# A change to a kernel

A Trainium2 kernel in Tile for eight cores. Each change is traced through the code before it is run; then its result is given, and at the end why.

## The reference

~~~python
import numpy as np
import jax
import jax.numpy as jnp
def _softmax(x, axis=-1):
    return jax.nn.softmax(x, axis=axis)
def _gelu(x):
    return jax.nn.gelu(x, approximate=True)
def _silu(x):
    return jax.nn.silu(x)
def _sigmoid(x):
    return jax.nn.sigmoid(x)
def _layernorm(x, axis=-1, eps=1e-05):
    m = jnp.mean(x, axis=axis, keepdims=True)
    v = jnp.var(x, axis=axis, keepdims=True)
    return (x - m) / jnp.sqrt(v + eps)
def _scatter_add(tgt, idx, src, axis=0):
    return tgt.at[idx].add(src)
def _segment_sum(src, seg, n):
    return jax.ops.segment_sum(src, seg, n)
kernel_name = 'mk_xattn_ffn_d1_seqx_r2_393e41'
def setup_float32(seed: int=0):
    np.random.seed(seed)
    _w = jnp.asarray
    def _rec_inputs():
        import jax
        import jax.numpy as jnp
        _rk = jax.random.key(0)
        x = -0.0003929 + 0.9999 * jax.random.normal(jax.random.fold_in(_rk, 1), (32, 512, 512), jnp.float32)
        _lenS = 512 - jax.random.randint(jax.random.fold_in(_rk, 7), (32,), 0, max(1, 512 // 4) + 1, jnp.int32)
        _lenS2 = 512 - jax.random.randint(jax.random.fold_in(_rk, 8), (32,), 0, max(1, 512 // 4) + 1, jnp.int32)
        _ctx_1024P = jax.random.normal(jax.random.fold_in(_rk, 11), (32, 16, 512), jnp.float32)
        _ctx_1024c = jax.random.dirichlet(jax.random.fold_in(_rk, 511), 0.3 * jnp.ones((16,), jnp.float32), (32, 512))
        _ctx_1024t = jnp.einsum('bsk,bkd->bsd', _ctx_1024c, _ctx_1024P)
        _ctx_1024t = _ctx_1024t * jax.lax.rsqrt(jnp.mean(jnp.square(_ctx_1024t)) + 1e-12) * 0.953939
        ctx_1024 = -1.52775e-05 + 0.999936 * (_ctx_1024t + 0.3 * jax.random.normal(jax.random.fold_in(_rk, 611), (32, 512, 512), jnp.float32))
        return (x, ctx_1024)
    x, ctx_1024 = _rec_inputs()
    def _L0_xattn_setup():
        import jax, jax.numpy as jnp
        import numpy as np
        DIM = 512
        key = jax.random.key(0)
        k1, k2, k3, k4 = jax.random.split(key, 4)
        decoder_states = jax.random.normal(k1, (32, 256, DIM), dtype=jnp.float32)
        encoder_states = jax.random.normal(k2, (32, 512, DIM), dtype=jnp.float32)
        bound = 1.0 / np.sqrt(2 * DIM)
        mlp_weight = jax.random.uniform(k3, (1, 2 * DIM), minval=-bound, maxval=bound, dtype=jnp.float32)
        mlp_bias = jax.random.uniform(k4, (1,), minval=-bound, maxval=bound, dtype=jnp.float32)
        return {'decoder_states': decoder_states, 'encoder_states': encoder_states, 'step': 0, 'mlp_weight': mlp_weight, 'mlp_bias': mlp_bias}
    _L0_xattn_all = _L0_xattn_setup()
    _L0_xattn_in = {k: v for k, v in _L0_xattn_all.items() if k in ('mlp_weight', 'mlp_bias')}
    del _L0_xattn_all
    def _L0_ffn_setup():
        import jax, jax.numpy as jnp
        import numpy as np
        B, S, H, E = (2, 4096, 512, 8)
        SCALE = 0.5
        key = jax.random.key(0)
        k1, k2 = jax.random.split(key)
        x = jax.random.normal(k1, (B, S, H), dtype=jnp.float32)
        gate_w = jax.random.normal(k2, (E, H), dtype=jnp.float32) * 0.02
        coeff = SCALE * (1.0 + 0.05 * jnp.arange(E, dtype=jnp.float32))
        expert_w = coeff[:, None, None] * jnp.eye(H, dtype=jnp.float32)
        return {'x': x, 'gate_w': gate_w, 'expert_w': expert_w}
    _L0_ffn_all = _L0_ffn_setup()
    _L0_ffn_in = {k: v for k, v in _L0_ffn_all.items() if k in ('gate_w', 'expert_w')}
    del _L0_ffn_all
    return {'x': x, 'ctx_1024': ctx_1024, 'L0_xattn_mlp_weight': _L0_xattn_in['mlp_weight'], 'L0_xattn_mlp_bias': _L0_xattn_in['mlp_bias'], 'L0_ffn_gate_w': _L0_ffn_in['gate_w'], 'L0_ffn_expert_w': _L0_ffn_in['expert_w']}
def reference_float32(x, ctx_1024, L0_xattn_mlp_weight, L0_xattn_mlp_bias, L0_ffn_gate_w, L0_ffn_expert_w):
    import jax
    import jax.numpy as jnp
    def _L0_xattn_ref(decoder_states, encoder_states, step, mlp_weight, mlp_bias):
        import jax, jax.numpy as jnp
        import numpy as np
        DIM = 512
        w = mlp_weight[0]
        w_enc, w_dec = (w[:DIM], w[DIM:])
        enc_proj = encoder_states @ w_enc
        dec_proj = decoder_states @ w_dec
        attn = dec_proj[:, :, None] + enc_proj[:, None, :] + mlp_bias[0]
        return attn
    def _L0_ffn_ref(x, gate_w, expert_w):
        import jax, jax.numpy as jnp
        import numpy as np
        B, S, H, E = (2, 4096, 512, 8)
        SCALE = 0.5
        scores = jnp.einsum('bsh,eh->bse', x, gate_w)
        chosen = jnp.argmax(scores, axis=-1)
        onehot = jax.nn.one_hot(chosen, gate_w.shape[0], dtype=x.dtype)
        expert_out = jnp.einsum('bsh,efh->bsef', x, expert_w)
        return x + jnp.einsum('bsef,bse->bsf', expert_out, onehot)
    x = x + _L0_xattn_ref(_layernorm(x, axis=-1), ctx_1024, 0, L0_xattn_mlp_weight, L0_xattn_mlp_bias)
    x = x + _L0_ffn_ref(_layernorm(x, axis=-1), L0_ffn_gate_w, L0_ffn_expert_w)
    return x
_drawn_inputs = setup_float32
def setup_float32(seed=0):
    import zlib
    import numpy as np
    out = dict(_drawn_inputs(seed))
    spreads = {}
    factors = {}
    for name, (base, spread) in spreads.items():
        noise = np.random.default_rng([zlib.crc32(name.encode()), seed]).standard_normal(out[name].shape)
        drawn = base * np.exp(spread * noise) if base else spread * noise
        out[name] = jnp.asarray(drawn.astype(out[name].dtype))
    for name, factor in factors.items():
        out[name] = (out[name] * factor).astype(out[name].dtype)
    return out
def setup_inputs():
    return {k: jnp.asarray(v).astype(jnp.bfloat16) for k, v in setup_float32(0).items()}
def reference(**inputs):
    out = reference_float32(**{k: v.astype(jnp.float32) for k, v in inputs.items()})
    return jax.tree.map(lambda v: v.astype(jnp.bfloat16), out)
~~~

## The kernel

This version passes the check below.

~~~python
import concourse.bass as bass
import concourse.tile as tile
from concourse import mybir
from concourse.libnrt import logical_to_physical_core_id, get_dma_mask_from_physical, PhysicalAddress
ALU = mybir.AluOpType
AF = mybir.ActivationFunctionType
AX = mybir.AxisListType
def input_shard_spec():
    s = (("core_a", "core_b", "hbm"), None, None)
    return {"x": s, "ctx_1024": s}
NB = 4
def route(arm):
    base = arm.logical - arm.logical % 8
    dst = logical_to_physical_core_id(base, arm.node_id_4, trn_type="TRN2")
    mask = get_dma_mask_from_physical(arm.pa.phys, dst)
    return PhysicalAddress.from_phys(dst).pnc, arm.pa.rid, mask
def kernel(tc, ins, outs):
    nc = tc.nc
    bf = mybir.dt.bfloat16
    f32 = mybir.dt.float32
    x, ctx = ins["x"], ins["ctx_1024"]
    gw, ew = ins["L0_ffn_gate_w"], ins["L0_ffn_expert_w"]
    mw, mb = ins["L0_xattn_mlp_weight"], ins["L0_xattn_mlp_bias"]
    out = outs[0]
    ET = mybir.EngineType
    with tc.sbuf_pool(name="sb", bufs=1) as sb, tc.sbuf_pool(name="wk", bufs=2) as wk:
        recv = [sb.tile([128, 7, 4 * 512], bf, name=f"recv{j}") for j in range(2)]
        mine = [sb.tile([128, 4, 512], bf, name=f"mine{j}") for j in range(NB)]
        ident = sb.tile([128, 128], bf, name="ident")
        nc.gpsimd.memset(ident[:], 0.0)
        nc.gpsimd.affine_select(out=ident[:], in_=ident[:], compare_op=ALU.not_equal, fill=1.0, base=0, pattern=[[-1, 128]], channel_multiplier=1)
        ones = sb.tile([128, 128], bf, name="ones")
        nc.vector.memset(ones[:], 1.0)
        eps = sb.tile([128, 1], f32, name="eps")
        nc.vector.memset(eps[:], 1e-5)
        wenc = sb.tile([128, 512], bf, name="wenc")
        wdec = sb.tile([128, 512], bf, name="wdec")
        bias = sb.tile([128, 1], bf, name="bias")
        nc.scalar.dma_start(out=wenc[:], in_=mw[0:1, 0:512].broadcast_to([128, 512]))
        nc.scalar.dma_start(out=wdec[:], in_=mw[0:1, 512:1024].broadcast_to([128, 512]))
        nc.scalar.dma_start(out=bias[:], in_=mb.rearrange("(a b) -> a b", a=1).broadcast_to([128, 1]))
        g9 = sb.tile([9, 512], bf, name="g9")
        nc.scalar.dma_start(out=g9[0:8, :], in_=gw[:, :])
        nc.scalar.dma_start(out=g9[8:9, :], in_=mw[0:1, 512:1024])
        wsum = sb.tile([128, 1], f32, name="wsum")
        nc.vector.reduce_sum(out=wsum[:], in_=wdec[:], axis=AX.X)
        wp = sb.tile([128, 512], bf, name="wp")
        wm = sb.tile([128, 1], f32, name="wm")
        nc.vector.tensor_scalar(out=wm[:], in0=wsum[:], scalar1=-1.0 / 512, scalar2=None, op0=ALU.mult)
        nc.vector.tensor_scalar(out=wp[:], in0=wdec[:], scalar1=wm[:], scalar2=None, op0=ALU.add)
        WT = sb.tile([128, 8, 4, 512], bf, name="WT")
        gT = sb.tile([128, 4, 9], bf, name="gT")
        wp_T = None
        xts, cts = [], []
        for b in range(NB):
            xt = sb.tile([128, 4, 512], bf, name=f"xt{b}")
            xts.append(xt)
        nc.sync.dma_start(out=xts[0][:], in_=x[0].rearrange("(p r) h -> p r h", r=4))
        recv_all = recv
        with tc.psum_pool(name="ptr", bufs=2) as ptr, tc.psum_pool(name="pz", bufs=3) as pz, tc.psum_pool(name="psm", bufs=1) as psm:
            wpg = sb.tile([1, 512], bf, name="wpg")
            gp = ptr.tile([128, 4, 128], bf, name="tp")
            for c in range(4):
                nc.tensor.transpose(gp[:, c, 0:9], g9[0:9, 128 * c:128 * c + 128], ident[0:9, 0:9])
            nc.vector.tensor_copy(out=gT[:], in_=gp[:, :, 0:9])
            nc.vector.tensor_scalar(out=gT[:, :, 8:9], in0=gT[:, :, 8:9], scalar1=wm[:], scalar2=None, op0=ALU.add)
            for e in range(8):
                wl = wk.tile([128, 4, 512], bf, name="wl")
                nc.scalar.dma_start(out=wl[:], in_=ew[e].rearrange("(c p) h -> p c h", p=128))
                for hc in range(4):
                    tp = ptr.tile([128, 4, 128], bf, name="tp")
                    for fc in range(4):
                        nc.tensor.transpose(tp[:, fc, :], wl[:, fc, 128 * hc:128 * hc + 128], ident[:])
                    if hc % 2 == 0:
                        nc.vector.tensor_copy(out=WT[:, e, hc, :], in_=tp[:].rearrange("p a b -> p (a b)"))
                    else:
                        nc.scalar.copy(out=WT[:, e, hc, :], in_=tp[:].rearrange("p a b -> p (a b)"))
            for b in range(NB):
                xt = xts[b]
                if b:
                    nc.sync.dma_start(out=xt[:], in_=x[b].rearrange("(p r) h -> p r h", r=4))
                ct = wk.tile([128, 4, 512], bf, name="ct")
                nc.sync.dma_start(out=ct[:], in_=ctx[b].rearrange("(r p) h -> p r h", p=128))
                prod = wk.tile([128, 4, 512], bf, name="prod")
                nc.vector.tensor_tensor(out=prod[:], in0=ct[:], in1=wenc[:].unsqueeze(1).broadcast_to([128, 4, 512]), op=ALU.mult)
                ep = pz.tile([128, 512], f32, name="z")
                for r in range(4):
                    for hc in range(4):
                        nc.tensor.matmul(out=ep[:, 128 * r:128 * r + 128], lhsT=prod[:, r, 128 * hc:128 * hc + 128], rhs=ident[:], start=(hc == 0), stop=(hc == 3))
                es = wk.tile([128, 512], bf, name="es")
                nc.scalar.copy(out=es[:], in_=ep[:])
                eb = pz.tile([128, 512], f32, name="z")
                nc.tensor.matmul(out=eb[:], lhsT=ones[:], rhs=es[:], start=True, stop=True)
                E = wk.tile([128, 512], bf, name="E")
                esum = wk.tile([128, 2], f32, name="esum")
                nc.scalar.activation(out=E[:], in_=eb[:], func=AF.Copy, accum_out=esum[:, 0:1])
                junk = wk.tile([128, 512], bf, name="junk")
                nc.vector.scalar_tensor_tensor(out=junk[:], in0=E[:], scalar=1.0, in1=wp[:], op0=ALU.mult, op1=ALU.mult, accum_out=esum[:, 1:2])
                u = wk.tile([128, 4, 512], bf, name="u")
                n = wk.tile([128, 4, 512], bf, name="n")
                v = wk.tile([128, 4, 512], f32, name="v")
                nT = wk.tile([128, 4, 512], bf, name="nT")
                st = wk.tile([128, 4, 6], f32, name="st")
                mv = wk.tile([128, 4, 2], f32, name="mv")
                sx = wk.tile([128, 4], f32, name="sx")
                for r in range(4):
                    nc.vector.tensor_tensor(out=u[:, r], in0=xt[:, r], in1=E[:], op=ALU.add)
                    nc.vector.bn_stats(out=st[:, r], in_=u[:, r])
                    nc.vector.bn_aggr(out=mv[:, r], in_=st[:, r])
                    j2 = wk.tile([128, 512], bf, name="j2")
                    nc.scalar.activation(out=j2[:], in_=xt[:, r], func=AF.Square, accum_out=sx[:, r:r + 1])
                mu, var = mv[:, :, 0], mv[:, :, 1]
                rstd = wk.tile([128, 4], f32, name="rstd")
                std = wk.tile([128, 4], f32, name="std")
                nc.scalar.activation(out=std[:], in_=var, func=AF.Sqrt, bias=eps[:])
                nc.vector.reciprocal(out=rstd[:], in_=std[:])
                mx = wk.tile([128, 4], f32, name="mx")
                em = wk.tile([128, 1], f32, name="em")
                nc.vector.tensor_scalar(out=em[:], in0=esum[:, 0:1], scalar1=1.0 / 512, scalar2=None, op0=ALU.mult)
                nc.vector.tensor_scalar(out=mx[:], in0=mu, scalar1=em[:], scalar2=None, op0=ALU.subtract)
                m2 = wk.tile([128, 4], f32, name="m2")
                nc.vector.tensor_tensor(out=m2[:], in0=mx[:], in1=mx[:], op=ALU.mult)
                vx = wk.tile([128, 4], f32, name="vx")
                nc.vector.scalar_tensor_tensor(out=vx[:], in0=sx[:], scalar=1.0 / 512, in1=m2[:], op0=ALU.mult, op1=ALU.subtract)
                rx = wk.tile([128, 4], f32, name="rx")
                nc.scalar.activation(out=rx[:], in_=vx[:], func=AF.Sqrt, bias=eps[:])
                nc.vector.reciprocal(out=rx[:], in_=rx[:])
                sc = psm.tile([128, 4, 16], f32, name="sc")
                for r in range(4):
                    nc.vector.tensor_scalar(out=n[:, r], in0=u[:, r], scalar1=mv[:, r, 0:1], scalar2=rstd[:, r:r + 1], op0=ALU.subtract, op1=ALU.mult)
                    tp = ptr.tile([128, 4, 128], bf, name="tp")
                    for hc in range(4):
                        nc.tensor.transpose(tp[:, hc, :], n[:, r, 128 * hc:128 * hc + 128], ident[:])
                    nc.vector.tensor_copy(out=nT[:, :, 128 * r:128 * r + 128], in_=tp[:])
                    for hc in range(4):
                        nc.tensor.matmul(out=sc[:, r, 0:9], lhsT=nT[:, hc, 128 * r:128 * r + 128], rhs=gT[:, hc, :], start=(hc == 0), stop=(hc == 3))
                c0 = wk.tile([128, 4], f32, name="c0")
                nc.vector.tensor_tensor(out=c0[:], in0=sc[:, :, 8], in1=std[:], op=ALU.mult)
                nc.vector.tensor_scalar(out=c0[:], in0=c0[:], scalar1=esum[:, 1:2], scalar2=None, op0=ALU.subtract)
                nc.vector.tensor_tensor(out=c0[:], in0=c0[:], in1=rx[:], op=ALU.mult)
                c1 = wk.tile([128, 4], f32, name="c1")
                nc.vector.tensor_tensor(out=c1[:], in0=mu, in1=rstd[:], op=ALU.mult)
                nc.vector.tensor_tensor(out=c0[:], in0=c0[:], in1=c1[:], op=ALU.subtract)
                bi = wk.tile([128, 1], f32, name="bi")
                nc.vector.tensor_copy(out=bi[:], in_=bias[:])
                nc.vector.tensor_scalar(out=c0[:], in0=c0[:], scalar1=bi[:], scalar2=None, op0=ALU.add)
                r1 = wk.tile([128, 4], f32, name="r1")
                nc.vector.tensor_scalar(out=r1[:], in0=rstd[:], scalar1=1.0, scalar2=None, op0=ALU.add)
                mxs = wk.tile([128, 4], f32, name="mxs")
                nc.vector.reduce_max(out=mxs[:], in_=sc[:, :, 0:8], axis=AX.X)
                key = wk.tile([128, 4, 8], f32, name="key")
                nc.vector.tensor_tensor(out=key[:], in0=sc[:, :, 0:8], in1=mxs[:].unsqueeze(2).broadcast_to([128, 4, 8]), op=ALU.is_ge)
                wt8 = wk.tile([128, 8], f32, name="wt8")
                for e in range(8):
                    nc.gpsimd.memset(wt8[:, e:e + 1], 8.0 - e)
                nc.vector.tensor_tensor(out=key[:], in0=key[:], in1=wt8[:].unsqueeze(1).broadcast_to([128, 4, 8]), op=ALU.mult)
                nc.vector.reduce_max(out=mxs[:], in_=key[:], axis=AX.X)
                oh = wk.tile([128, 4, 8], f32, name="oh")
                nc.vector.tensor_tensor(out=oh[:], in0=key[:], in1=mxs[:].unsqueeze(2).broadcast_to([128, 4, 8]), op=ALU.is_equal)
                for r in range(4):
                    acc = v[:, r]
                    nc.vector.tensor_scalar(out=acc, in0=u[:, r], scalar1=r1[:, r:r + 1], scalar2=c0[:, r:r + 1], op0=ALU.mult, op1=ALU.add)
                    for e in range(8):
                        z = pz.tile([128, 512], f32, name="z")
                        for hc in range(4):
                            nc.tensor.matmul(out=z[:], lhsT=nT[:, hc, 128 * r:128 * r + 128], rhs=WT[:, e, hc, :], start=(hc == 0), stop=(hc == 3))
                        o = acc if e < 7 else mine[b][:, r]
                        nc.vector.scalar_tensor_tensor(out=o, in0=z[:], scalar=oh[:, r, e:e + 1], in1=acc, op0=ALU.mult, op1=ALU.add)
        for h in range(2):
            with tc.collective(replica_groups=[list(range(8))], shared_outs=[r[:] for r in recv], sems=2, alternate_barrier_sems=True) as cc:
                for arm in tc.SwitchCoreId([ET.Pool, ET.SP], n=256):
                    rk = arm.logical % 8
                    pid, rid, mask = route(arm)
                    if rk == 0:
                        cc.wait_entry_barrier(synchronizes=[rr[:] for rr in recv])
                        for q in range(2):
                            j = 2 * h + q
                            cc.wait_inc(cc.sems[q], 3 * 16 + 4 * 8, acquire=[recv[q][:]])
                            nc.sync.dma_start(out=out[j].rearrange("(p r) h -> p r h", p=128), in_=mine[j][:])
                            for k in range(7):
                                nc.sync.dma_start(out=out[4 * (k + 1) + j].rearrange("(p r) h -> p r h", p=128), in_=recv[q][:, k].rearrange("p (r h) -> p r h", r=4))
                    else:
                        for q in range(2):
                            j = 2 * h + q
                            cc.remote_dma(recv[q][:, rk - 1, :], mine[j][:].rearrange("p r h -> p (r h)"), remote_sem=cc.sems[q], pid=pid, routing_id=rid, dma_engine_mask=mask)
~~~

## The check

Each version is built for the chip and then run in the instruction-level simulator with its race detector on. The run must end, and the outputs must be finite and agree with the reference within bounds. A version can fail by a data race, a semaphore race, a deadlock, NaN or inf, wrong values, a read of memory that it has not written, or a refusal by the build. The simulator fills memory that was never written with NaN and refuses most reads of bytes that still belong to an earlier tile. Tile gives a tile its slot at its first write; tiles of one tag take their slots in the order in which the code first writes them, while other ready work may be reordered; a deadlock over slots is found when the kernel is built.

## Change 1, to the kernel above

~~~diff
--- before.py
+++ after.py
@@ -5,10 +5,15 @@
 ALU = mybir.AluOpType
 AF = mybir.ActivationFunctionType
 AX = mybir.AxisListType
+NB = 4
+NSTAT = 8
+NOVER = 7
+NU = NSTAT + NOVER
+NS = 64 * NU
+BIG = 12582912.0
 def input_shard_spec():
     s = (("core_a", "core_b", "hbm"), None, None)
     return {"x": s, "ctx_1024": s}
-NB = 4
 def route(arm):
     base = arm.logical - arm.logical % 8
     dst = logical_to_physical_core_id(base, arm.node_id_4, trn_type="TRN2")
@@ -18,168 +23,302 @@
     nc = tc.nc
     bf = mybir.dt.bfloat16
     f32 = mybir.dt.float32
+    i32 = mybir.dt.int32
+    u32 = mybir.dt.uint32
+    u16 = mybir.dt.uint16
+    ET = mybir.EngineType
     x, ctx = ins["x"], ins["ctx_1024"]
     gw, ew = ins["L0_ffn_gate_w"], ins["L0_ffn_expert_w"]
     mw, mb = ins["L0_xattn_mlp_weight"], ins["L0_xattn_mlp_bias"]
     out = outs[0]
-    ET = mybir.EngineType
-    with tc.sbuf_pool(name="sb", bufs=1) as sb, tc.sbuf_pool(name="wk", bufs=2) as wk:
+    V, S, G, T = nc.vector, nc.scalar, nc.gpsimd, nc.tensor
+    def words(ap):
+        return ap.rearrange("p a b -> p (a b)").bitcast(u32)
+    with tc.sbuf_pool(name="sb", bufs=1) as sb, tc.sbuf_pool(name="wk", bufs=2) as wk, tc.sbuf_pool(name="wo", bufs=5) as wop, \
+            tc.psum_pool(name="ptr", bufs=2) as ptr, tc.psum_pool(name="pz", bufs=2) as pz, \
+            tc.psum_pool(name="po", bufs=2) as po, tc.psum_pool(name="psm", bufs=2) as psm:
         recv = [sb.tile([128, 7, 4 * 512], bf, name=f"recv{j}") for j in range(2)]
-        mine = [sb.tile([128, 4, 512], bf, name=f"mine{j}") for j in range(NB)]
-        ident = sb.tile([128, 128], bf, name="ident")
-        nc.gpsimd.memset(ident[:], 0.0)
-        nc.gpsimd.affine_select(out=ident[:], in_=ident[:], compare_op=ALU.not_equal, fill=1.0, base=0, pattern=[[-1, 128]], channel_multiplier=1)
-        ones = sb.tile([128, 128], bf, name="ones")
-        nc.vector.memset(ones[:], 1.0)
-        eps = sb.tile([128, 1], f32, name="eps")
-        nc.vector.memset(eps[:], 1e-5)
+        xs_ = [sb.tile([128, 4, 512], bf, name=f"xt{b}") for b in range(NB)]
+        cs_ = [sb.tile([128, 4, 512], bf, name=f"ct{b}") for b in range(NB)]
+        WT = sb.tile([128, 8, 4, 512], bf, name="WT")
+        def load(b):
+            nc.sync.dma_start(out=cs_[b][:], in_=ctx[b].rearrange("(r p) h -> p r h", p=128))
+            nc.sync.dma_start(out=xs_[b][:], in_=x[b].rearrange("(p r) h -> p r h", r=4))
         wenc = sb.tile([128, 512], bf, name="wenc")
         wdec = sb.tile([128, 512], bf, name="wdec")
         bias = sb.tile([128, 1], bf, name="bias")
-        nc.scalar.dma_start(out=wenc[:], in_=mw[0:1, 0:512].broadcast_to([128, 512]))
-        nc.scalar.dma_start(out=wdec[:], in_=mw[0:1, 512:1024].broadcast_to([128, 512]))
-        nc.scalar.dma_start(out=bias[:], in_=mb.rearrange("(a b) -> a b", a=1).broadcast_to([128, 1]))
         g9 = sb.tile([9, 512], bf, name="g9")
-        nc.scalar.dma_start(out=g9[0:8, :], in_=gw[:, :])
-        nc.scalar.dma_start(out=g9[8:9, :], in_=mw[0:1, 512:1024])
-        wsum = sb.tile([128, 1], f32, name="wsum")
-        nc.vector.reduce_sum(out=wsum[:], in_=wdec[:], axis=AX.X)
+        nc.sync.dma_start(out=wenc[:], in_=mw[0:1, 0:512].broadcast_to([128, 512]))
+        load(0)
+        S.dma_start(out=g9[0:8, :], in_=gw[:, :])
+        S.dma_start(out=g9[8:9, :], in_=mw[0:1, 512:1024])
+        S.dma_start(out=wdec[:], in_=mw[0:1, 512:1024].broadcast_to([128, 512]))
+        S.dma_start(out=bias[:], in_=mb.rearrange("(a b) -> a b", a=1).broadcast_to([128, 1]))
+        wls = {}
+        def loadw(e):
+            wls[e] = wop.tile([128, 4, 512], bf, name="wo")
+            nc.sync.dma_start(out=wls[e][:], in_=ew[e].rearrange("(c p) h -> p c h", p=128))
+        ident = sb.tile([128, 128], bf, name="ident")
+        G.memset(ident[:], 0.0)
+        G.affine_select(out=ident[:], in_=ident[:], compare_op=ALU.not_equal, fill=1.0, base=0, pattern=[[-1, 128]], channel_multiplier=1)
+        ones = sb.tile([128, 128], bf, name="ones")
+        V.memset(ones[:], 1.0)
+        tri = sb.tile([128, 128], bf, name="tri")
+        G.affine_select(out=tri[:], in_=ones[:], compare_op=ALU.is_gt, fill=0.0, base=0, pattern=[[1, 128]], channel_multiplier=-1)
+        eps = sb.tile([128, 1], f32, name="eps")
+        V.memset(eps[:], 1e-5)
+        iv = sb.tile([128, 64], i32, name="iv")
+        G.iota(iv[:], pattern=[[1, 64]], base=0, channel_multiplier=0)
+        io = sb.tile([128, 64], f32, name="io")
+        V.tensor_copy(out=io[:], in_=iv[:])
+        pi = sb.tile([128, 1], i32, name="pi")
+        G.iota(pi[:], pattern=[[0, 1]], base=0, channel_multiplier=1)
+        pc = sb.tile([128, 1], f32, name="pc")
+        V.tensor_copy(out=pc[:], in_=pi[:])
+        pd = sb.tile([128, 1], f32, name="pd")
+        V.tensor_scalar(out=pd[:], in0=pc[:], scalar1=-7.5, scalar2=1.0 / 16, op0=ALU.add, op1=ALU.mult)
+        V.tensor_scalar(out=pd[:], in0=pd[:], scalar1=BIG, scalar2=BIG, op0=ALU.add, op1=ALU.subtract)
+        pm = sb.tile([128, 1], f32, name="pm")
+        V.scalar_tensor_tensor(out=pm[:], in0=pd[:], scalar=-16.0, in1=pc[:], op0=ALU.mult, op1=ALU.add)
+        g8 = sb.tile([128, 8], f32, name="g8")
+        V.tensor_scalar(out=g8[:], in0=io[:, 0:8], scalar1=pd[:], scalar2=None, op0=ALU.is_equal)
+        am = sb.tile([128, 2, 8, 16], bf, name="am")
+        V.tensor_scalar(out=am[:, 1], in0=io[:, 0:16].unsqueeze(1).broadcast_to([128, 8, 16]), scalar1=pm[:], scalar2=None, op0=ALU.is_equal)
+        V.tensor_scalar(out=am[:, 0], in0=am[:, 1], scalar1=16.0, scalar2=None, op0=ALU.mult)
+        wt8 = sb.tile([128, 8], f32, name="wt8")
+        V.tensor_scalar(out=wt8[:], in0=io[:, 0:8], scalar1=-1.0, scalar2=8.0, op0=ALU.mult, op1=ALU.add)
+        c64 = sb.tile([128, 8], f32, name="c64")
+        V.tensor_scalar(out=c64[:], in0=io[:, 0:8], scalar1=64.0, scalar2=-448.0, op0=ALU.mult, op1=ALU.add)
+        thr = sb.tile([128, 7], f32, name="thr")
+        V.tensor_scalar(out=thr[:], in0=io[:, 0:7], scalar1=64.0, scalar2=64.0, op0=ALU.mult, op1=ALU.add)
+        r128 = sb.tile([128, 4], f32, name="r128")
+        V.tensor_scalar(out=r128[:], in0=io[:, 0:4], scalar1=128.0, scalar2=None, op0=ALU.mult)
+        one8 = sb.tile([128, 8], f32, name="one8")
+        V.memset(one8[:], 1.0)
+        idxBs = [sb.tile([128, 33], u16, name=f"idxB{i}") for i in range(2)]
+        for t in idxBs:
+            V.memset(t[:], 0)
+        biasf = sb.tile([128, 1], f32, name="biasf")
+        V.tensor_copy(out=biasf[:], in_=bias[:])
+        wm = sb.tile([128, 1], f32, name="wm")
+        V.reduce_sum(out=wm[:], in_=wdec[:], axis=AX.X)
+        V.tensor_scalar(out=wm[:], in0=wm[:], scalar1=-1.0 / 512, scalar2=None, op0=ALU.mult)
         wp = sb.tile([128, 512], bf, name="wp")
-        wm = sb.tile([128, 1], f32, name="wm")
-        nc.vector.tensor_scalar(out=wm[:], in0=wsum[:], scalar1=-1.0 / 512, scalar2=None, op0=ALU.mult)
-        nc.vector.tensor_scalar(out=wp[:], in0=wdec[:], scalar1=wm[:], scalar2=None, op0=ALU.add)
-        WT = sb.tile([128, 8, 4, 512], bf, name="WT")
+        V.tensor_scalar(out=wp[:], in0=wdec[:], scalar1=wm[:], scalar2=None, op0=ALU.add)
         gT = sb.tile([128, 4, 9], bf, name="gT")
-        wp_T = None
-        xts, cts = [], []
-        for b in range(NB):
-            xt = sb.tile([128, 4, 512], bf, name=f"xt{b}")
-            xts.append(xt)
-        nc.sync.dma_start(out=xts[0][:], in_=x[0].rearrange("(p r) h -> p r h", r=4))
-        recv_all = recv
-        with tc.psum_pool(name="ptr", bufs=2) as ptr, tc.psum_pool(name="pz", bufs=3) as pz, tc.psum_pool(name="psm", bufs=1) as psm:
-            wpg = sb.tile([1, 512], bf, name="wpg")
-            gp = ptr.tile([128, 4, 128], bf, name="tp")
-            for c in range(4):
-                nc.tensor.transpose(gp[:, c, 0:9], g9[0:9, 128 * c:128 * c + 128], ident[0:9, 0:9])
-            nc.vector.tensor_copy(out=gT[:], in_=gp[:, :, 0:9])
-            nc.vector.tensor_scalar(out=gT[:, :, 8:9], in0=gT[:, :, 8:9], scalar1=wm[:], scalar2=None, op0=ALU.add)
-            for e in range(8):
-                wl = wk.tile([128, 4, 512], bf, name="wl")
-                nc.scalar.dma_start(out=wl[:], in_=ew[e].rearrange("(c p) h -> p c h", p=128))
+        gp = ptr.tile([128, 4, 128], bf, name="tp")
+        for c in range(4):
+            T.transpose(gp[:, c, 0:9], g9[0:9, 128 * c:128 * c + 128], ident[0:9, 0:9])
+        V.tensor_copy(out=gT[:], in_=gp[:, :, 0:9])
+        V.tensor_scalar(out=gT[:, :, 8:9], in0=gT[:, :, 8:9], scalar1=wm[:], scalar2=None, op0=ALU.add)
+        def setw(e):
+            for hc in range(4):
+                tp = ptr.tile([128, 4, 128], bf, name="tp")
+                for fc in range(4):
+                    T.transpose(tp[:, fc, :], wls[e][:, fc, 128 * hc:128 * hc + 128], ident[:])
+                dst, src = WT[:, e, hc, :], tp[:].rearrange("p a b -> p (a b)")
+                if hc % 2 == 0:
+                    V.tensor_copy(out=dst, in_=src)
+                else:
+                    S.copy(out=dst, in_=src)
+        st_ = {}
+        def front(b):
+            d = st_[b] = {}
+            xt, ct = xs_[b], cs_[b]
+            V.tensor_tensor(out=ct[:], in0=ct[:], in1=wenc[:].unsqueeze(1).broadcast_to([128, 4, 512]), op=ALU.mult)
+            ep = po.tile([128, 512], f32, name="po")
+            for r in range(4):
                 for hc in range(4):
-                    tp = ptr.tile([128, 4, 128], bf, name="tp")
+                    T.matmul(out=ep[:, 128 * r:128 * r + 128], lhsT=ct[:, r, 128 * hc:128 * hc + 128], rhs=ident[:], start=(hc == 0), stop=(hc == 3))
+            es = wk.tile([128, 512], bf, name="es")
+            S.copy(out=es[:], in_=ep[:])
+            eb = po.tile([128, 512], f32, name="po")
+            T.matmul(out=eb[:], lhsT=ones[:], rhs=es[:], start=True, stop=True)
+            E = wk.tile([128, 512], bf, name="E")
+            esum = wk.tile([128, 2], f32, name="esum")
+            S.activation(out=E[:], in_=eb[:], func=AF.Copy, accum_out=esum[:, 0:1])
+            junk = wk.tile([128, 512], bf, name="junk")
+            V.scalar_tensor_tensor(out=junk[:], in0=E[:], scalar=1.0, in1=wp[:], op0=ALU.mult, op1=ALU.mult, accum_out=esum[:, 1:2])
+            st = wk.tile([128, 4, 6], f32, name="st")
+            mv = wk.tile([128, 4, 2], f32, name="mv")
+            sx = wk.tile([128, 4], f32, name="sx")
+            vv = wk.tile([128, 2, 4], f32, name="vv")
+            sd = wk.tile([128, 2, 4], f32, name="sd")
+            rs = wk.tile([128, 2, 4], f32, name="rs")
+            for r in range(4):
+                j2 = wk.tile([128, 512], bf, name="j2")
+                S.activation(out=j2[:], in_=xt[:, r], func=AF.Square, accum_out=sx[:, r:r + 1])
+                V.tensor_tensor(out=xt[:, r], in0=xt[:, r], in1=E[:], op=ALU.add)
+                V.bn_stats(out=st[:, r], in_=xt[:, r])
+                V.bn_aggr(out=mv[:, r], in_=st[:, r])
+            mu = mv[:, :, 0]
+            mx = wk.tile([128, 4], f32, name="mx")
+            V.tensor_scalar(out=mx[:], in0=mu, scalar1=512.0, scalar2=esum[:, 0:1], op0=ALU.mult, op1=ALU.subtract)
+            V.scalar_tensor_tensor(out=mx[:], in0=mx[:], scalar=1.0 / (512 * 512), in1=mx[:], op0=ALU.mult, op1=ALU.mult)
+            V.scalar_tensor_tensor(out=vv[:, 1], in0=sx[:], scalar=1.0 / 512, in1=mx[:], op0=ALU.mult, op1=ALU.subtract)
+            V.tensor_copy(out=vv[:, 0], in_=mv[:, :, 1])
+            S.activation(out=sd[:], in_=vv[:], func=AF.Sqrt, bias=eps[:])
+            V.reciprocal(out=rs[:], in_=sd[:])
+            std, rstd, rx = sd[:, 0], rs[:, 0], rs[:, 1]
+            nT = d["nT"] = wk.tile([128, 2, 512, 2], bf, name="nT")
+            sm = psm.tile([128, 512], f32, name="sm")
+            sc = sm[:, 0:64].rearrange("p (r c) -> p r c", r=4)
+            for r in range(4):
+                V.tensor_scalar(out=xt[:, r], in0=xt[:, r], scalar1=mv[:, r, 0:1], scalar2=rstd[:, r:r + 1], op0=ALU.subtract, op1=ALU.mult)
+                tp = ptr.tile([128, 2, 2, 128], bf, name="tp")
+                for hc in range(4):
+                    T.transpose(tp[:, hc // 2, hc % 2, :], xt[:, r, 128 * hc:128 * hc + 128], ident[:])
+                S.copy(out=nT[:, :, 128 * r:128 * r + 128, :].rearrange("p a t k -> p a k t"), in_=tp[:])
+                for hc in range(4):
+                    T.matmul(out=sc[:, r, 0:9], lhsT=nT[:, hc // 2, 128 * r:128 * r + 128, hc % 2], rhs=gT[:, hc, :], start=(hc == 0), stop=(hc == 3))
+            B4 = [128, 4, 8]
+            def b4(ap):
+                return ap.unsqueeze(2).broadcast_to(B4)
+            def b8(ap):
+                return ap.unsqueeze(1).broadcast_to(B4)
+            mk = wk.tile([128, 4], f32, name="mk")
+            key = wk.tile(B4, f32, name="key")
+            oh = wk.tile(B4, bf, name="oh")
+            V.reduce_max(out=mk[:], in_=sc[:, :, 0:8], axis=AX.X)
+            V.tensor_tensor(out=key[:], in0=sc[:, :, 0:8], in1=b4(mk[:]), op=ALU.is_ge)
+            V.tensor_tensor(out=key[:], in0=key[:], in1=b8(wt8[:]), op=ALU.mult)
+            V.reduce_max(out=mk[:], in_=key[:], axis=AX.X)
+            V.tensor_tensor(out=oh[:], in0=key[:], in1=b4(mk[:]), op=ALU.is_equal)
+            c0 = d["c0"] = wk.tile([128, 4], f32, name="c0")
+            V.tensor_tensor(out=c0[:], in0=sc[:, :, 8], in1=std, op=ALU.mult)
+            V.scalar_tensor_tensor(out=c0[:], in0=c0[:], scalar=esum[:, 1:2], in1=rx, op0=ALU.subtract, op1=ALU.mult)
+            V.scalar_tensor_tensor(out=c0[:], in0=c0[:], scalar=biasf[:], in1=mu, op0=ALU.add, op1=ALU.add)
+            dg = d["dg"] = wk.tile([128, 4, 128], bf, name="dg")
+            s1 = wk.tile([128, 4], f32, name="s1")
+            V.tensor_scalar(out=s1[:], in0=std, scalar1=1.0, scalar2=None, op0=ALU.add)
+            for r in range(4):
+                V.tensor_scalar(out=dg[:, r], in0=ident[:], scalar1=s1[:, r:r + 1], scalar2=None, op0=ALU.mult)
+            ohf = oh[:].rearrange("p r e -> p (r e)")
+            rk = sm[:, 64:96]
+            tt = sm[:, 96:104]
+            T.matmul(out=rk, lhsT=tri[:], rhs=ohf, start=True, stop=False)
+            T.matmul(out=rk[:, 8:32], lhsT=ones[:], rhs=ohf[:, 0:24], start=False, stop=False)
+            T.matmul(out=rk[:, 16:32], lhsT=ones[:], rhs=ohf[:, 0:16], start=False, stop=False)
+            T.matmul(out=rk[:, 24:32], lhsT=ones[:], rhs=ohf[:, 0:8], start=False, stop=True)
+            for r in range(4):
+                T.matmul(out=tt, lhsT=ones[:], rhs=oh[:, r, :], start=(r == 0), stop=(r == 3))
+            cmp = wk.tile([128, 8, 7], f32, name="cmp")
+            V.tensor_tensor(out=cmp[:], in0=tt.unsqueeze(2).broadcast_to([128, 8, 7]), in1=thr[:].unsqueeze(1).broadcast_to([128, 8, 7]), op=ALU.is_gt)
+            nO = wk.tile([128, 8], f32, name="nO")
+            V.reduce_sum(out=nO[:], in_=cmp[:], axis=AX.X)
+            inc = wk.tile([128, 8], f32, name="inc")
+            V.tensor_tensor_scan(out=inc[:], data0=one8[:], data1=nO[:], initial=0.0, op0=ALU.mult, op1=ALU.add)
+            V.tensor_tensor(out=nO[:], in0=inc[:], in1=nO[:], op=ALU.subtract)
+            D = wk.tile([128, 8], f32, name="D")
+            O = wk.tile([128, 8], f32, name="O")
+            V.scalar_tensor_tensor(out=D[:], in0=nO[:], scalar=-64.0, in1=c64[:], op0=ALU.mult, op1=ALU.add)
+            V.tensor_scalar(out=O[:], in0=nO[:], scalar1=64.0, scalar2=448.0, op0=ALU.mult, op1=ALU.add)
+            rk3 = rk.rearrange("p (r e) -> p r e", r=4)
+            t = wk.tile(B4, f32, name="t")
+            V.scalar_tensor_tensor(out=t[:], in0=rk3, scalar=64.0, in1=b8(D[:]), op0=ALU.is_lt, op1=ALU.mult)
+            V.tensor_tensor(out=t[:], in0=t[:], in1=rk3, op=ALU.add)
+            V.tensor_tensor(out=t[:], in0=t[:], in1=b8(O[:]), op=ALU.add)
+            V.tensor_tensor(out=t[:], in0=t[:], in1=oh[:], op=ALU.mult)
+            sl = wk.tile([128, 4], f32, name="sl")
+            V.reduce_sum(out=sl[:], in_=t[:], axis=AX.X)
+            sq = wk.tile([128, 4], f32, name="sq")
+            V.tensor_scalar(out=sq[:], in0=sl[:], scalar1=-7.5, scalar2=1.0 / 16, op0=ALU.add, op1=ALU.mult)
+            V.tensor_scalar(out=sq[:], in0=sq[:], scalar1=BIG, scalar2=BIG, op0=ALU.add, op1=ALU.subtract)
+            sr = wk.tile([128, 4], f32, name="sr")
+            V.scalar_tensor_tensor(out=sr[:], in0=sq[:], scalar=-16.0, in1=sl[:], op0=ALU.mult, op1=ALU.add)
+            a0 = wk.tile([128, 4, 16], f32, name="a0")
+            a1 = wk.tile([128, 4, 2, 8, 16], bf, name="a1")
+            eq = wk.tile([128, 4, 60], bf, name="eq")
+            V.tensor_tensor(out=a0[:], in0=io[:, 0:16].unsqueeze(1).broadcast_to([128, 4, 16]), in1=sr[:].unsqueeze(2).broadcast_to([128, 4, 16]), op=ALU.is_equal)
+            V.tensor_tensor(out=eq[:], in0=io[:, 0:60].unsqueeze(1).broadcast_to([128, 4, 60]), in1=sq[:].unsqueeze(2).broadcast_to([128, 4, 60]), op=ALU.is_equal)
+            for r in range(4):
+                src = a0[:, r].unsqueeze(1).broadcast_to([128, 8, 16])
+                V.tensor_scalar(out=a1[:, r, 0], in0=src, scalar1=pc[:], scalar2=None, op0=ALU.mult)
+                V.tensor_scalar(out=a1[:, r, 1], in0=src, scalar1=128.0 * r, scalar2=None, op0=ALU.mult)
+            fi = sm[:, 128:188]
+            for r in range(4):
+                for k in range(2):
+                    T.matmul(out=fi, lhsT=a1[:, r, k].rearrange("p a b -> p (a b)"), rhs=eq[:, r, :], start=(r == 0 and k == 0), stop=(r == 3 and k == 1))
+            idxF = d["idxF"] = wk.tile([128, 60], u16, name="idxF")
+            V.tensor_copy(out=idxF[:], in_=fi)
+            hl = wk.tile([128, 2, 4, 8], bf, name="hl")
+            V.tensor_tensor(out=hl[:, 0], in0=b4(sq[:]), in1=b8(g8[:]), op=ALU.mult)
+            V.tensor_tensor(out=hl[:, 1], in0=b4(sr[:]), in1=b8(g8[:]), op=ALU.mult)
+            bi = sm[:, 192:224]
+            for k in range(2):
+                T.matmul(out=bi, lhsT=am[:, k].rearrange("p a b -> p (a b)"), rhs=hl[:, k].rearrange("p r g -> p (r g)"), start=(k == 0), stop=(k == 1))
+            idxB = d["idxB"] = idxBs[b % 2]
+            V.tensor_copy(out=idxB[:, 0:32], in_=bi)
+            oc = wk.tile([1, 7, 8], f32, name="oc")
+            V.tensor_tensor(out=oc[:], in0=inc[0:1, :].unsqueeze(1).broadcast_to([1, 7, 8]), in1=io[0:1, 0:7].unsqueeze(2).broadcast_to([1, 7, 8]), op=ALU.is_le)
+            of = wk.tile([1, 7], f32, name="of")
+            V.reduce_sum(out=of[:], in_=oc[:], axis=AX.X)
+            ov = d["ov"] = wk.tile([1, 7], i32, name="ov")
+            V.tensor_scalar(out=ov[:], in0=of[:], scalar1=7.0, scalar2=None, op0=ALU.min)
+        def mid(b):
+            d = st_[b]
+            xs = wk.tile([128, 2, NS, 2], bf, name="xs")
+            for k in range(2):
+                G.indirect_copy(words(xs[:, k]), words(d["nT"][:, k]), d["idxF"][:], i_know_this_is_slow=True)
+            wos = []
+            for j in range(NOVER):
+                w = wop.tile([128, 4, 512], bf, name="wo")
+                v = G.value_load(d["ov"][0:1, j:j + 1], min_val=0, max_val=7)
+                G.tensor_copy(out=words(w[:]), in_=WT[:, bass.ds(v, 1)].rearrange("p a b c -> p (a b c)").bitcast(u32))
+                wos.append(w)
+            zT = d["zT"] = wk.tile([128, 2, NS, 2], bf, name="zT", bufs=1)
+            for u0 in range(0, NU, 2):
+                n = min(2, NU - u0)
+                z = pz.tile([128, 2, 128, 2], f32, name="z")
+                for u in range(u0, u0 + n):
                     for fc in range(4):
-                        nc.tensor.transpose(tp[:, fc, :], wl[:, fc, 128 * hc:128 * hc + 128], ident[:])
-                    if hc % 2 == 0:
-                        nc.vector.tensor_copy(out=WT[:, e, hc, :], in_=tp[:].rearrange("p a b -> p (a b)"))
-                    else:
-                        nc.scalar.copy(out=WT[:, e, hc, :], in_=tp[:].rearrange("p a b -> p (a b)"))
-            for b in range(NB):
-                xt = xts[b]
-                if b:
-                    nc.sync.dma_start(out=xt[:], in_=x[b].rearrange("(p r) h -> p r h", r=4))
-                ct = wk.tile([128, 4, 512], bf, name="ct")
-                nc.sync.dma_start(out=ct[:], in_=ctx[b].rearrange("(r p) h -> p r h", p=128))
-                prod = wk.tile([128, 4, 512], bf, name="prod")
-                nc.vector.tensor_tensor(out=prod[:], in0=ct[:], in1=wenc[:].unsqueeze(1).broadcast_to([128, 4, 512]), op=ALU.mult)
-                ep = pz.tile([128, 512], f32, name="z")
-                for r in range(4):
-                    for hc in range(4):
-                        nc.tensor.matmul(out=ep[:, 128 * r:128 * r + 128], lhsT=prod[:, r, 128 * hc:128 * hc + 128], rhs=ident[:], start=(hc == 0), stop=(hc == 3))
-                es = wk.tile([128, 512], bf, name="es")
-                nc.scalar.copy(out=es[:], in_=ep[:])
-                eb = pz.tile([128, 512], f32, name="z")
-                nc.tensor.matmul(out=eb[:], lhsT=ones[:], rhs=es[:], start=True, stop=True)
-                E = wk.tile([128, 512], bf, name="E")
-                esum = wk.tile([128, 2], f32, name="esum")
-                nc.scalar.activation(out=E[:], in_=eb[:], func=AF.Copy, accum_out=esum[:, 0:1])
-                junk = wk.tile([128, 512], bf, name="junk")
-                nc.vector.scalar_tensor_tensor(out=junk[:], in0=E[:], scalar=1.0, in1=wp[:], op0=ALU.mult, op1=ALU.mult, accum_out=esum[:, 1:2])
-                u = wk.tile([128, 4, 512], bf, name="u")
-                n = wk.tile([128, 4, 512], bf, name="n")
-                v = wk.tile([128, 4, 512], f32, name="v")
-                nT = wk.tile([128, 4, 512], bf, name="nT")
-                st = wk.tile([128, 4, 6], f32, name="st")
-                mv = wk.tile([128, 4, 2], f32, name="mv")
-                sx = wk.tile([128, 4], f32, name="sx")
-                for r in range(4):
-                    nc.vector.tensor_tensor(out=u[:, r], in0=xt[:, r], in1=E[:], op=ALU.add)
-                    nc.vector.bn_stats(out=st[:, r], in_=u[:, r])
-                    nc.vector.bn_aggr(out=mv[:, r], in_=st[:, r])
-                    j2 = wk.tile([128, 512], bf, name="j2")
-                    nc.scalar.activation(out=j2[:], in_=xt[:, r], func=AF.Square, accum_out=sx[:, r:r + 1])
-                mu, var = mv[:, :, 0], mv[:, :, 1]
-                rstd = wk.tile([128, 4], f32, name="rstd")
-                std = wk.tile([128, 4], f32, name="std")
-                nc.scalar.activation(out=std[:], in_=var, func=AF.Sqrt, bias=eps[:])
-                nc.vector.reciprocal(out=rstd[:], in_=std[:])
-                mx = wk.tile([128, 4], f32, name="mx")
-                em = wk.tile([128, 1], f32, name="em")
-                nc.vector.tensor_scalar(out=em[:], in0=esum[:, 0:1], scalar1=1.0 / 512, scalar2=None, op0=ALU.mult)
-                nc.vector.tensor_scalar(out=mx[:], in0=mu, scalar1=em[:], scalar2=None, op0=ALU.subtract)
-                m2 = wk.tile([128, 4], f32, name="m2")
-                nc.vector.tensor_tensor(out=m2[:], in0=mx[:], in1=mx[:], op=ALU.mult)
-                vx = wk.tile([128, 4], f32, name="vx")
-                nc.vector.scalar_tensor_tensor(out=vx[:], in0=sx[:], scalar=1.0 / 512, in1=m2[:], op0=ALU.mult, op1=ALU.subtract)
-                rx = wk.tile([128, 4], f32, name="rx")
-                nc.scalar.activation(out=rx[:], in_=vx[:], func=AF.Sqrt, bias=eps[:])
-                nc.vector.reciprocal(out=rx[:], in_=rx[:])
-                sc = psm.tile([128, 4, 16], f32, name="sc")
-                for r in range(4):
-                    nc.vector.tensor_scalar(out=n[:, r], in0=u[:, r], scalar1=mv[:, r, 0:1], scalar2=rstd[:, r:r + 1], op0=ALU.subtract, op1=ALU.mult)
-                    tp = ptr.tile([128, 4, 128], bf, name="tp")
-                    for hc in range(4):
-                        nc.tensor.transpose(tp[:, hc, :], n[:, r, 128 * hc:128 * hc + 128], ident[:])
-                    nc.vector.tensor_copy(out=nT[:, :, 128 * r:128 * r + 128], in_=tp[:])
-                    for hc in range(4):
-                        nc.tensor.matmul(out=sc[:, r, 0:9], lhsT=nT[:, hc, 128 * r:128 * r + 128], rhs=gT[:, hc, :], start=(hc == 0), stop=(hc == 3))
-                c0 = wk.tile([128, 4], f32, name="c0")
-                nc.vector.tensor_tensor(out=c0[:], in0=sc[:, :, 8], in1=std[:], op=ALU.mult)
-                nc.vector.tensor_scalar(out=c0[:], in0=c0[:], scalar1=esum[:, 1:2], scalar2=None, op0=ALU.subtract)
-                nc.vector.tensor_tensor(out=c0[:], in0=c0[:], in1=rx[:], op=ALU.mult)
-                c1 = wk.tile([128, 4], f32, name="c1")
-                nc.vector.tensor_tensor(out=c1[:], in0=mu, in1=rstd[:], op=ALU.mult)
-                nc.vector.tensor_tensor(out=c0[:], in0=c0[:], in1=c1[:], op=ALU.subtract)
-                bi = wk.tile([128, 1], f32, name="bi")
-                nc.vector.tensor_copy(out=bi[:], in_=bias[:])
-                nc.vector.tensor_scalar(out=c0[:], in0=c0[:], scalar1=bi[:], scalar2=None, op0=ALU.add)
-                r1 = wk.tile([128, 4], f32, name="r1")
-                nc.vector.tensor_scalar(out=r1[:], in0=rstd[:], scalar1=1.0, scalar2=None, op0=ALU.add)
-                mxs = wk.tile([128, 4], f32, name="mxs")
-                nc.vector.reduce_max(out=mxs[:], in_=sc[:, :, 0:8], axis=AX.X)
-                key = wk.tile([128, 4, 8], f32, name="key")
-                nc.vector.tensor_tensor(out=key[:], in0=sc[:, :, 0:8], in1=mxs[:].unsqueeze(2).broadcast_to([128, 4, 8]), op=ALU.is_ge)
-                wt8 = wk.tile([128, 8], f32, name="wt8")
-                for e in range(8):
-                    nc.gpsimd.memset(wt8[:, e:e + 1], 8.0 - e)
-                nc.vector.tensor_tensor(out=key[:], in0=key[:], in1=wt8[:].unsqueeze(1).broadcast_to([128, 4, 8]), op=ALU.mult)
-                nc.vector.reduce_max(out=mxs[:], in_=key[:], axis=AX.X)
-                oh = wk.tile([128, 4, 8], f32, name="oh")
-                nc.vector.tensor_tensor(out=oh[:], in0=key[:], in1=mxs[:].unsqueeze(2).broadcast_to([128, 4, 8]), op=ALU.is_equal)
-                for r in range(4):
-                    acc = v[:, r]
-                    nc.vector.tensor_scalar(out=acc, in0=u[:, r], scalar1=r1[:, r:r + 1], scalar2=c0[:, r:r + 1], op0=ALU.mult, op1=ALU.add)
-                    for e in range(8):
-                        z = pz.tile([128, 512], f32, name="z")
                         for hc in range(4):
-                            nc.tensor.matmul(out=z[:], lhsT=nT[:, hc, 128 * r:128 * r + 128], rhs=WT[:, e, hc, :], start=(hc == 0), stop=(hc == 3))
-                        o = acc if e < 7 else mine[b][:, r]
-                        nc.vector.scalar_tensor_tensor(out=o, in0=z[:], scalar=oh[:, r, e:e + 1], in1=acc, op0=ALU.mult, op1=ALU.add)
-        for h in range(2):
-            with tc.collective(replica_groups=[list(range(8))], shared_outs=[r[:] for r in recv], sems=2, alternate_barrier_sems=True) as cc:
+                            lhsT = WT[:, u, hc, 128 * fc:128 * fc + 128] if u < NSTAT else wos[u - NSTAT][:, hc, 128 * fc:128 * fc + 128]
+                            T.matmul(out=z[:, fc // 2, 64 * (u - u0):64 * (u - u0) + 64, fc % 2], lhsT=lhsT, rhs=xs[:, hc // 2, 64 * u:64 * u + 64, hc % 2], start=(hc == 0), stop=(hc == 3))
+                dst, src = zT[:, :, 64 * u0:64 * (u0 + n), :], z[:, :, 0:64 * n, :]
+                if (u0 // 2) % 2:
+                    V.tensor_copy(out=dst, in_=src)
+                else:
+                    S.copy(out=dst, in_=src)
+        def back(b):
+            d = st_[b]
+            xt = xs_[b]
+            zb = wk.tile([128, 2, 516, 2], bf, name="zb")
+            for k in range(2):
+                G.indirect_copy(words(zb[:, k]), words(d["zT"][:, k]), d["idxB"][:], i_know_this_is_slow=True)
+            for r in range(4):
+                p = po.tile([128, 512], f32, name="po")
+                T.matmul(out=p[:], lhsT=d["dg"][:, r], rhs=xt[:, r], start=True, stop=False)
+                for fc in range(4):
+                    T.matmul(out=p[:, 128 * fc:128 * fc + 128], lhsT=zb[:, fc // 2, 128 * r:128 * r + 128, fc % 2], rhs=ident[:], start=False, stop=(fc == 3))
+                S.activation(out=xt[:, r], in_=p[:], func=AF.Identity, bias=d["c0"][:, r:r + 1])
+        def send(b):
+            rv = recv[b % 2]
+            with tc.collective(replica_groups=[list(range(8))], shared_outs=[rv[:]], sems=1, alternate_barrier_sems=True) as cc:
                 for arm in tc.SwitchCoreId([ET.Pool, ET.SP], n=256):
                     rk = arm.logical % 8
                     pid, rid, mask = route(arm)
                     if rk == 0:
-                        cc.wait_entry_barrier(synchronizes=[rr[:] for rr in recv])
-                        for q in range(2):
-                            j = 2 * h + q
-                            cc.wait_inc(cc.sems[q], 3 * 16 + 4 * 8, acquire=[recv[q][:]])
-                            nc.sync.dma_start(out=out[j].rearrange("(p r) h -> p r h", p=128), in_=mine[j][:])
-                            for k in range(7):
-                                nc.sync.dma_start(out=out[4 * (k + 1) + j].rearrange("(p r) h -> p r h", p=128), in_=recv[q][:, k].rearrange("p (r h) -> p r h", r=4))
+                        cc.wait_entry_barrier(synchronizes=[rv[:]])
+                        nc.sync.dma_start(out=out[b].rearrange("(p r) h -> p r h", p=128), in_=xs_[b][:])
+                        cc.wait_inc(cc.sems[0], 3 * 16 + 4 * 8, acquire=[rv[:]])
+                        for k in range(7):
+                            nc.sync.dma_start(out=out[4 * (k + 1) + b].rearrange("(p r) h -> p r h", p=128), in_=rv[:, k].rearrange("p (r h) -> p r h", r=4))
                     else:
-                        for q in range(2):
-                            j = 2 * h + q
-                            cc.remote_dma(recv[q][:, rk - 1, :], mine[j][:].rearrange("p r h -> p (r h)"), remote_sem=cc.sems[q], pid=pid, routing_id=rid, dma_engine_mask=mask)
+                        cc.remote_dma(rv[:, rk - 1, :], xs_[b][:].rearrange("p r h -> p (r h)"), remote_sem=cc.sems[0], pid=pid, routing_id=rid, dma_engine_mask=mask)
+        for e in range(4):
+            loadw(e)
+        load(1)
+        for e in range(4, 8):
+            loadw(e)
+        load(2)
+        load(3)
+        front(0)
+        for e in range(8):
+            setw(e)
+        for b in range(NB):
+            mid(b)
+            if b + 1 < NB:
+                front(b + 1)
+            back(b)
+            send(b)
~~~

### Trace

1. Hunks in order.
- Constants: `NU = 15`, `NS = 960`, `BIG = 1.5*2^23`.
- Pools: `wo` with five slots is added; PSUM becomes `ptr` 2, `pz` 2, `po` 2, `psm` 2.
- `mine` goes; `xs_`, `cs_` persist, and results return into `xs_[b]`.
- New constants: `tri`, `io`, `pd`, `pm`, `am`, `thr`, `c64`, `idxBs`.
- `front`: the old statistics, plus slot ranks and the two index tables.
- `mid`: gather, seven dynamic weight copies, matmuls over 15 units of 64 tokens.
- `back`: gather back, diagonal matmul, bias.
- `send`: four collectives with one semaphore each, instead of two with two.

2. Does the space fit?
- `sb`: recv 57344, xs_ 16384, cs_ 16384, WT 32768, four 1024-byte tiles 4096, five of 256 1280, am 512, fourteen padded to 32 448, idxBs 192, gT 96. Sum 129504.
- `wo`: 5*4096 = 20480.
- `wk`, one copy: es, E, junk, j2, dg 5120; nT 4096; xs 7680; zb 4128; a1 2048; medium tiles 1856; nineteen of 32 608. Sum 25536, twice 51072, plus the single zT 7680.
- Total 208736. The Trainium skill's SBUF page gives about 208 KiB usable. About 4,100 bytes remain.
- PSUM: `z` is 2*128*2*4 = 2048 bytes, one bank; every other tile is at most a bank. 2+2+2+2 = 8 banks, exactly full.

3. Can `wo` deadlock? `loadw(0..4)` fill five slots; `loadw(5)` needs the transposes of `setw(0)`, which need only load 0, `ident` and a `tp` slot. `front(0)` needs only `load(0)`, issued earlier. In `mid`, copies 0 to 4 take slots; copy 5 needs unit 8's matmuls, which need `xs`, a `z` slot and, of the copies, copy 0 alone. Units 8, 9 free two slots, and copies 5, 6 follow. Pool's next gather, in `back`, comes after these. No cycle.

4. Are there ever more than seven overflow units? `nO` counts thresholds 64..448 exceeded, so ceil(n/64)-1 for n>0. With k nonempty experts the sum is at most (512+63k)/64 - k = 8 - k/64, so 7. A single expert with 512 tokens gives exactly 7. Slot values stay at or below 959.

5. Are ranks right? `tri` keeps m-p>0, so the first matmul counts earlier partitions within one r. The next three add ohf shifted by 8, 16, 24: r=1 gets r0; r=2 gets r1 and r0; r=3 gets r2, r1, r0. The first has `start=True` over all 32 columns, setting their bits, so the later sub-column writes add. `tt` clears the bank's bits only after that group has ended in TensorE queue order; data stays, as the PSUM page states. `sc`, already complete, survives too.

6. Slot formula: rank<64 gives rank + O + D = rank + 64e. Rank 64 gives 64 + 64*excl + 448 = 512 + 64*excl, unit 8+excl. `inc` is the inclusive scan, and `nO` becomes exclusive before `D` and `O`. `ov[j]` counts experts with inc<=j: with inc = 0,0,1,..., j=0 gives 2, the owner of unit 8. Unused units give 8, capped to 7 by `ALU.min`, within the loaded range.

7. Rounding: (s-7.5)/16 is q plus at most 0.469 either side, so adding and subtracting `BIG` yields q. `sr` = s-16q.

8. Forward index: fi at partition 16a+b, column q sums token number pc+128r where sr=b and sq=q. Factors 0..127 and 0, 128, 256, 384 are exact in bf16. The 60 columns by 16 partitions make 960 indices for 960 words. Empty slots give 0, a valid word, whose product nobody selects.

9. Backward index: token 128r+t must sit at partition t%16, column 8r+t//16. `am` selects p%16, `hl` selects p//16 with sq and sr; 16*sq+sr is exact. Output has 516 words, `idxB` 33 columns; the last column was cleared by `V.memset(t[:], 0)`. So no unwritten index and no index beyond 959.

10. Layouts: `nT` is [p, a, token, k] with h = 128*(2a+k)+p; a word carries chunks hc = 2a, 2a+1. `xs[:, hc // 2, 64*u:.., hc % 2]` unpacks it alike. `z[:, fc // 2, .., fc % 2]` writes stepped columns; each hc==0 clears the bank's bits, but the fc groups run one after another, so no partial sum is lost. At u0=14, n=1 and the copy reads 0:64, all written. `zT` is complete over 0..959.

11. Dynamic copy: `WT[:, bass.ds(v, 1)]` viewed as 1024 u32 matches `words(w[:])`. Would u32 spoil bits? The Vector engine page calls moving bf16 as 32-bit integers a same-bytes move for VectorE; for a GpSimd copy the Trainium skill does not say. The builder's handling of bitcast on a register offset is not printed either; this is a residual doubt.

12. Operand legality: each `V` op takes at most one PSUM input (`sc` with `std`, `rk3` with `D`, `tt` with `thr`). Pool touches SBUF only. Pointer scalars are f32. `reduce_sum` outputs are f32.

13. Algebra: xt now holds n=(u-mu)*rstd. `dg` is std+1, so n*(std+1)+mu = u+n, and `c0` = dec + bias + mu. The `zb` matmul against `ident` adds the expert term to columns whose bits the diagonal matmul has set. The bf16 diagonal and bf16 `zT` cost about 0.2 to 0.4 percent, comparable to bf16 output.

14. Buffer turnover: `front(b+1)` precedes `back(b)`. dg, c0, nT, idxF have two slots; `idxBs` alternates by parity; `zT` is single, rewritten in `mid(1)` after `back(0)` reads it. `xs_[b]` is written last by the activation in `back(b)` and never after `send(b)`.

15. Collectives: seven senders, one DMA each onto `cc.sems[0]`, matching `3 * 16 + 4 * 8`. `recv[0]` returns at b=2; `wait_entry_barrier(synchronizes=[rv[:]])` follows the reads of b=0, which Tile sees as accesses of rv. Early arrivals for b+1 would need rank 0 inside b+1, after its wait for b. The body of `tc.collective` is not printed, including whether a sender waits for the barrier; nothing printed leaves the reuse unordered.

16. Weighing: no certain fault appears. The riskiest new access is the u32 weight copy from a register offset, feeding `wos`; its range is closed by `op0=ALU.min` and the min/max of `value_load`. Next come the roughly 4,100 bytes of SBUF margin and four collectives reusing barrier semaphores. The forecast is a pass.

Verdict before the run: it passes the check (chance of passing: 72 in 100).

### Result

The version passed the check.

## Why change 1 passed

A near version gave wrong values:

~~~text
AssertionError: relative error 5.158635e-02 > 2e-2
assert 0.05158634966184757 < 0.02
~~~

From that version to this one:

~~~diff
--- before.py
+++ after.py
@@ -11,5 +11,5 @@
 NU = NSTAT + NOVER
 NS = 64 * NU
-BIG = 8388608.0
+BIG = 12582912.0
 def input_shard_spec():
     s = (("core_a", "core_b", "hbm"), None, None)
~~~

The fragile place is the rounding `scalar1=BIG, scalar2=BIG, op0=ALU.add, op1=ALU.subtract`, used for `pd` and `sq`. Its input (s-7.5)/16 is negative for s = 0 to 7, starting at -0.469. The Vector engine page gives fp32 compute; the rest is fp32 arithmetic.

With `BIG = 12582912.0`, 1.5*2^23, every sum stays between 2^23 and 2^24, where fp32 steps by 1, so s = 0 to 15 all give 0.

The near version's 8388608.0 is 2^23. A negative input lands just below it, where the step is 0.5, so s = 0 to 3 give -0.5.

For partitions 0 to 3, `pd` then matches no column of `g8`. Their `hl` entries vanish, so the backward index of those 16 tokens per batch entry is 0 and they fetch slot 0. In `sq`, slots 0 to 3 match no column of `eq`. Their forward index is 0, so expert 0's first tokens, up to four, receive token 0's data.

All indices stay in range and all values finite, so the run reports only `relative error 5.158635e-02 > 2e-2`. `BIG` is the only differing line.

The trace in hindsight. The forecast was right. Step 7 decided the real risk, but only in part: its 0.469 bound is right, yet it did not test negative inputs against the spacing of floats near `BIG`. Step 16 ranked other places as riskiest.

Step 3 is false in "`front(0)` needs only `load(0)`": it also needs `wenc` from a separate `nc.sync` DMA, and `g9`, `wdec` and `bias` from the scalar queue. None waits for the later loads.

Step 15 is loose in "after its wait for b": `cc.wait_inc` by default only declares a count and itself holds no engine; rank 0's later accesses to `rv` are among what waits. Step 15 also rested on the unprinted collective body, and step 11 on unprinted builder handling.

The pass settles the u32 dynamic copy, the space and the four collectives for this checker only; chip not run.

To carry over. When a change rounds by adding and subtracting a large fp32 constant, run the smallest input, negatives included, and check that the sum stays where the float spacing is 1: with 2^23 it falls below for negative inputs, with 1.5*2^23 it does not here.
